# A change to a kernel

A Trainium2 kernel in raw Bass for eight cores. Each change is traced through the code before it is run; then its result is given, and at the end why.

## The inputs

From the reference program:

~~~python
kernel_name = 'mk_prb_d1_jaxref_2048_3d7a72'
def setup_inputs(seed: int = 0):
    np.random.seed(seed)
    _w = jnp.asarray
    def _L0_attn_setup():
        import jax, jax.numpy as jnp
        import numpy as np
        EMBED_DIM = 2048
        NUM_HEADS = 16
        HEAD_DIM = EMBED_DIM // NUM_HEADS
        SCALE = HEAD_DIM ** (-0.5)
        NEG = -9000000000000000.0
        def _act_quant(x):
            s = 127.0 / jnp.clip(jnp.max(jnp.abs(x), axis=-1, keepdims=True), 1e-05)
            return jnp.clip(jnp.round(x * s), -128.0, 127.0) / s
        def _weight_quant(w):
            s = 1.0 / jnp.clip(jnp.mean(jnp.abs(w)), 1e-05)
            return jnp.clip(jnp.round(w * s), -1.0, 1.0) / s
        def _bitlinear(x, w):
            xq = x + jax.lax.stop_gradient(_act_quant(x) - x)
            wq = w + jax.lax.stop_gradient(_weight_quant(w) - w)
            return jnp.einsum('bnc,oc->bno', xq, wq)
        key = jax.random.key(seed)
        k1, k2, k3 = jax.random.split(key, 3)
        x = jax.random.normal(k1, (2, 2048, EMBED_DIM), dtype=jnp.float32)
        w_qkv = jax.random.normal(k2, (3 * EMBED_DIM, EMBED_DIM), dtype=jnp.float32) * EMBED_DIM ** (-0.5)
        w_proj = jax.random.normal(k3, (EMBED_DIM, EMBED_DIM), dtype=jnp.float32) * EMBED_DIM ** (-0.5)
        return {'x': x, 'w_qkv': w_qkv, 'w_proj': w_proj}
    _L0_attn_in = _L0_attn_setup()
    def _L0_ffn_setup():
        import jax, jax.numpy as jnp
        import numpy as np
        EPS_LN = 1e-05
        EPS_ACT = 1e-05
        EPS_W = 1e-08
        def _layer_norm(x):
            mu = jnp.mean(x, axis=-1, keepdims=True)
            xc = x - mu
            var = jnp.mean(xc * xc, axis=-1, keepdims=True)
            return xc * jax.lax.rsqrt(var + EPS_LN)
        def _activation_quant(x):
            scale = 127.0 / jnp.clip(jnp.max(jnp.abs(x), axis=-1, keepdims=True), EPS_ACT)
            return jnp.clip(jnp.round(x * scale), -128, 127) / scale
        def _weight_quant(w):
            scale = jnp.clip(jnp.mean(jnp.abs(w)), EPS_W)
            return jnp.clip(jnp.round(w / scale), -1, 1) * scale
        def _bitlinear(x, w, b):
            xn = _layer_norm(x)
            xq = _activation_quant(xn)
            wq = _weight_quant(w)
            return jnp.einsum('bsd,fd->bsf', xq, wq) + b
        key = jax.random.key(seed)
        k1, k2, k3, k4, k5 = jax.random.split(key, 5)
        d_model, d_ff = (2048, 8192)
        B, S = (4, 2048)
        x = jax.random.normal(k1, (B, S, d_model), dtype=jnp.float32)
        lim1 = 1.0 / np.sqrt(d_model)
        lim2 = 1.0 / np.sqrt(d_ff)
        w1 = jax.random.uniform(k2, (d_ff, d_model), jnp.float32, -lim1, lim1)
        b1 = jax.random.uniform(k3, (d_ff,), jnp.float32, -lim1, lim1)
        w2 = jax.random.uniform(k4, (d_model, d_ff), jnp.float32, -lim2, lim2)
        b2 = jax.random.uniform(k5, (d_model,), jnp.float32, -lim2, lim2)
        return {'x': x, 'w1': w1, 'b1': b1, 'w2': w2, 'b2': b2}
    _L0_ffn_in = _L0_ffn_setup()
    _d = {
        "L0_attn_x": _L0_attn_in["x"],
        "L0_attn_w_qkv": _L0_attn_in["w_qkv"],
        "L0_attn_w_proj": _L0_attn_in["w_proj"],
        "L0_ffn_w1": _L0_ffn_in["w1"],
        "L0_ffn_b1": _L0_ffn_in["b1"],
        "L0_ffn_w2": _L0_ffn_in["w2"],
        "L0_ffn_b2": _L0_ffn_in["b2"],
    }
    _x0 = _d["L0_attn_x"]
    _d["L0_attn_x"] = jax.random.normal(jax.random.fold_in(jax.random.key(seed), 1), (4, 2048, 2048), dtype=_x0.dtype)
    del _x0
    return _d
~~~

## The kernel

This version passes the check below. Parts that the changes do not touch are left out, as marked.

~~~python
import contextlib
import numpy as np
import ml_dtypes
import concourse.bass as bass
import concourse.mybir as mybir
# ... lines 6 to 12 stand in the diff
P = 128
C = 2048
F = 8192
H = 16
NOWN = 1024
TALL = 2048
CC = C // P
FC = F // P
NT = NOWN // P
NG = 8
LNEPS = 1.0e-5
ACTEPS = 1.0e-5
MAGIC = 12582912.0
# ... lines 26 to 30 left out
NSLOT = NG * 16
NA = 48
N1 = 64
NPJ = 16
N2 = 64
LASTUNIT = (3, 5, 9, 11, 19, 19)
# ... lines 37 to 40 left out
        self.sem = nc.alloc_semaphore(name)
        self.n = 0
        self.before = before.get(name, {}) if before else None
        self.named = book.setdefault(name, {})
    def up(self, key=None, by=1):
        self.n += by
        if key is not None:
            self.named[key] = self.n
        return by
    def at(self, key):
        return 1 if self.before is None else self.before[key]
class Ring:
# ... lines 53 to 55 left out
    def sem(self, k):
        return self.sems[k % self.n]
    def full(self, k):
        return 16 * (k // self.n + 1)
def nblk(i):
    return 2 * i + 2
def slot_of(sg):
    g, s = divmod(sg, 16)
# ... lines 64 to 66 left out
def chunks(u):
    return range(32 * (u - 4) // 28, 32 * (u - 3) // 28) if u >= 4 else range(0)
# ... lines 69 to 74 stand in the diff
    return (2, 3, 0, 1) if k < 4 else (0, 1)
def xbank(k, j, hh):
    return (8 * k if k < 4 else 32 + 4 * (k - 4)) + 2 * kinds(k).index(j) + hh
def xitem(i):
    k, r = divmod(i, 8) if i < 32 else (4 + (i - 32) // 4, (i - 32) % 4)
# ... lines 80 to 88 left out
def build_once(before):
# ... lines 90 to 103 left out
    o_d = nc.dram_tensor("o_d", [NOWN, C], BF16, kind="Internal")
# ... lines 105 to 109 left out
    def ring(name, n):
        return Ring(nc, name, n)
# ... lines 112 to 116 left out
    idb = const("idb", P, BF16, 2)
    idf = const("idf", P, F32, 4)
    ones = const("ones", P, F32, 4)
    msk = const("msk", 2 * P, BF16, 2)
    dg = const("dg", 512, F32, 4)
    kc = const("kc", 2, F32, 4)
# ... lines 123 to 133 left out
    wsc = const("wsc", 24, F32, 4)
    qs = const("qs", 8, F32, 4)
    dqv = const("dqv", 16, F32, 4)
    dq1 = const("dq1", 8, F32, 4)
    dqp = const("dqp", 8, F32, 4)
# ... lines 139 to 143 left out
    qst = const("qst", 32, F32, 4)
    hsum = const("hsum", 128, F32, 4)
    hsq = const("hsq", 128, F32, 4)
# ... lines 147 to 149 left out
    def at(name, cols, dt, kb):
        return nc.alloc_sbuf_tensor_at(name, [P, cols], dt, offset=MAP + int(kb * KB))
    xqT = at("xqT", CC * TALL, BF16, 0)
    kT = [at(f"kT{i}", TALL, BF16, 64 + 4 * i) for i in range(4)]
    qT = [at(f"qT{i}", NOWN, BF16, 80 + 2 * i) for i in range(4)]
    vv = [at(f"vv{i}", 16 * 256, BF16, 88 + 8 * i) for i in range(2)]
    pr = [at(f"pr{i}", 2048, BF16, 104 + 4 * i) for i in range(2)]
# ... lines 157 to 164 stand in the diff
    xlate = [at(f"xlate{i}", C, F32, (72, 96, 192, 184)[i]) for i in range(4)]
    xs = [xring[n % 6] for n in range(12)] + xlate
    xqb = [at(f"xqb{i}", C, BF16, 104 + 4 * i) for i in range(2)]
    yf = [at(f"yf{i}", C, F32, (112, 128)[i]) for i in range(2)]
# ... lines 169 to 181 stand in the diff
    ar = [at(f"ar{i}", 512, F32, 176 + 2 * i) for i in range(4)]
    qb = [at(f"qb{i}", 2048, BF16, 184 + 4 * i) for i in range(2)]
# ... lines 184 to 193 stand in the diff
        xT = [st.enter_context(nc.psum_tensor(f"xT{i}", [P, 1024], BF16)) for i in range(5)]
    with contextlib.ExitStack() as st:
        st.enter_context(nc.psum_tensor("xT_again", [P, 2560], F32))
        bcp = st.enter_context(nc.psum_tensor("bcp", [P, 512], F32))
        st.enter_context(nc.psum_tensor("ac_again", [P, 512], F32))
        scp = st.enter_context(nc.psum_tensor("scp", [P, 512], F32))
    with contextlib.ExitStack() as st:
# ... lines 201 to 203 left out
        ac = [st.enter_context(nc.psum_tensor(f"ac{i}", [P, 512], F32)) for i in range(2)]
    with contextlib.ExitStack() as st:
        bk = [st.enter_context(nc.psum_tensor(f"bk{i}", [P, 512], F32)) for i in range(8)]
    with contextlib.ExitStack() as st:
        st.enter_context(nc.psum_tensor("bk_again", [P, 2048], F32))
        bt = [st.enter_context(nc.psum_tensor(f"bt{i}", [P, 1024], BF16)) for i in range(4)]
    ld_const = sig("ld_const")
    ld_x = ring("ld_x", 8)
# ... lines 212 to 223 stand in the diff
    ld_hq = ring("ld_hq", 16)
    ld_xr = ring("ld_xr", 4)
    ld_hd = ring("ld_hd", 16)
    st_acc = ring("st_acc", 4)
    ld_acc = ring("ld_acc", 8)
    st_out = ring("st_out", 8)
    v_small = sig("v_small")
# ... lines 231 to 233 left out
    v_tern = sig("v_tern")
# ... lines 235 to 237 left out
    v_z = sig("v_z")
    v_run = sig("v_run")
    v_qp = sig("v_qp")
    v_hq = sig("v_hq")
    v_acc = sig("v_acc")
    v_out = sig("v_out")
    a_sum = sig("a_sum")
# ... lines 245 to 247 left out
    a_o = sig("a_o")
    a_h = sig("a_h")
    a_sq = sig("a_sq")
    a_qy = sig("a_qy")
    a_hs = sig("a_hs")
    a_hy = sig("a_hy")
    a_xp = sig("a_xp")
# ... lines 255 to 257 left out
    p_sc = sig("p_sc")
    p_u = sig("p_u")
# ... lines 260 to 262 left out
    p_f = sig("p_f")
    p_xp = sig("p_xp")
# ... lines 265 to 269 left out
    def piece_src(n):
        if n < NA:
            return wa[n, :, :]
        if n < NA + N1:
            return w1[n - NA, :, :]
# ... lines 275 to 287 stand in the diff
            s.dma_start(out=idb[:, :], in_=ident_b[:, :]).then_inc(ld_const.sem, ld_const.up(None, 16))
# ... lines 289 to 313 stand in the diff
            for b in range(2 * NT):
                s.wait_ge(st_hq.sem(b), st_hq.full(b))
# ... lines 316 to 318 left out
            for n in range(NA + 88, NA + N1 + NPJ + N2):
                load_piece(n)
        @block.gpsimd
        def _(g):
            def load_x(n):
                t = tiles(n // 2)[n % 2]
                g.dma_start(out=xs[n][:, :], in_=x_all[t * P:(t + 1) * P, :]).then_inc(ld_x.sem(n), 16)
# ... lines 326 to 338 left out
            g.wait_ge(a_sum.sem, a_sum.at(43))
# ... lines 340 to 342 left out
            g.wait_ge(a_sum.sem, a_sum.at(44))
            load_x(15)
            def store_o(gr):
# ... lines 346 to 352 stand in the diff
                    g.wait_ge(v_xq.sem, v_xq.at((7, 1)))
# ... lines 354 to 362 stand in the diff
                g.dma_start(out=b1s[f % 2][:, :], in_=b1[:, f * 512:(f + 1) * 512]).then_inc(ld_b1.sem(f), 16)
# ... lines 364 to 380 stand in the diff
            g.wait_ge(a_sq.sem, a_sq.at(127))
# ... lines 382 to 384 left out
            def store_acc(u):
                g.wait_ge(v_acc.sem, v_acc.at(u))
                g.dma_start(out=acc_d[u, :, :], in_=ar[u % 4][:, :]).then_inc(st_acc.sem(u), 16)
# ... lines 388 to 448 left out
            for t in range(NT):
                g.wait_ge(st_out.sem(24 + t), st_out.full(24 + t))
        @block.vector
        def _(v):
            def tern_half(n, h):
                lo, hi = h * 1024, (h + 1) * 1024
                if n < NA:
                    col = 0
                    if h == 0 and n >= 6:
                        v.wait_ge(p_u.sem, p_u.at((n // 6 - 1, LASTUNIT[n % 6])))
# ... lines 459 to 465 stand in the diff
                else:
                    col = 3
                    m = n - NA - N1 - NPJ
                    if h == 0 and m < 4:
                        v.wait_ge(p_f.sem, p_f.at((18, 7)))
                    elif h == 0 and m % 16 == 3:
                        v.wait_ge(p_f2.sem, p_f2.at(m // 16 * NT - 1))
                    elif h == 0:
# ... lines 474 to 482 stand in the diff
            def wscale_sum(col, lo, hi):
                v.wait_ge(a_sum.sem, a_sum.at(hi - 1))
                v.reduce_sum(wsc[:, 12 + col:13 + col], cs[:, lo:hi],
                             axis=AX).then_inc(v_small.sem, v_small.up(("wsum", col)))
            def wscale_fin(col, src, count, eps):
                v.wait_ge(p_sc.sem, p_sc.at(col))
                v.tensor_scalar(wsc[:, col:col + 1], src, 1.0 / count, eps, ALU.mult,
                                ALU.max).then_inc(v_small.sem, v_small.up())
                v.wait_ge(v_small.sem, v_small.n)
                v.reciprocal(wsc[:, 4 + col:5 + col], wsc[:, col:col + 1]).then_inc(
                    v_small.sem, v_small.up(("wsc", col)))
                v.wait_ge(v_small.sem, v_small.n)
            v.memset(kc[:, 0:1], MAGIC).then_inc(v_small.sem, v_small.up())
            v.memset(kc[:, 1:2], LNEPS).then_inc(v_small.sem, v_small.up("kc"))
            v.memset(ones[:, :], 1.0).then_inc(v_small.sem, v_small.up("ones"))
# ... lines 498 to 659 left out
            def pT_copy(sg, b):
# ... lines 661 to 663 left out
                if b == 0 and sg >= 2:
# ... lines 665 to 670 stand in the diff
                    pT_copy(sg - 2, 1)
                if sg < NSLOT:
                    gr, hd, i = slot_of(sg)
                    if sg == 80:
                        wscale_sum(1, NA, NA + N1)
# ... lines 676 to 681 stand in the diff
                    v.tensor_reduce(mx[:, sg % 2:sg % 2 + 1], sp_[:, 0:nblk(i) * P], op=ALU.max, axis=AX,
                                    negate=True).then_inc(v_nb.sem, v_nb.up())
                    v.wait_ge(v_nb.sem, v_nb.n)
                    v.tensor_tensor(nb[:, sg % 2:sg % 2 + 1], mx[:, sg % 2:sg % 2 + 1], qs[:, i:i + 1],
                                    ALU.mult).then_inc(v_nb.sem, v_nb.up(sg))
                if 1 <= sg <= NSLOT:
                    pT_copy(sg - 1, 0)
                    v.wait_ge(a_exp.sem, a_exp.at(sg - 1))
                    if sg >= 5:
                        v.wait_ge(a_o.sem, a_o.at(sg - 5))
                    v.reciprocal(rinv[:, (sg - 1) % 4:(sg - 1) % 4 + 1],
                                 rsum[:, (sg - 1) % 4:(sg - 1) % 4 + 1]).then_inc(v_nb.sem, v_nb.up(("ri", sg - 1)))
                if g < 7:
# ... lines 695 to 734 stand in the diff
                                ALU.mult).then_inc(v_small.sem, v_small.up())
                v.wait_ge(v_small.sem, v_small.n)
                v.reciprocal(qst[:, 16 + q:17 + q], qst[:, 8 + q:9 + q]).then_inc(
# ... lines 738 to 758 stand in the diff
            v.tensor_reduce(hst[:, 0:8], bass.AP(rmx, 0, [[NT * 512, P], [512, NT], [1, 512]]), op=ALU.max,
                            axis=AX).then_inc(v_small.sem, v_small.up())
            v.tensor_reduce(hst[:, 8:16], bass.AP(rmn, 0, [[NT * 512, P], [512, NT], [1, 512]]), op=ALU.min,
                            axis=AX).then_inc(v_small.sem, v_small.up())
            v.wait_ge(a_sq.sem, a_sq.at(127))
            v.tensor_reduce(hst[:, 16:24], bass.AP(hsum, 0, [[128, P], [16, NT], [1, 16]]), op=ALU.add,
                            axis=AX).then_inc(v_small.sem, v_small.up())
            v.tensor_reduce(hst[:, 24:32], bass.AP(hsq, 0, [[128, P], [16, NT], [1, 16]]), op=ALU.add,
                            axis=AX).then_inc(v_small.sem, v_small.up())
            v.wait_ge(v_small.sem, v_small.n)
            v.tensor_scalar(hst[:, 16:24], hst[:, 16:24], 1.0 / F, None, ALU.mult).then_inc(
# ... lines 770 to 802 left out
            v.tensor_scalar(dq2[:, 0:8], hst[:, 104:112], wsc[:, 3:4], None, ALU.mult).then_inc(
                v_small.sem, v_small.up("dq2"))
            v.tensor_scalar(dqp[:, 0:8], qst[:, 8:16], wsc[:, 2:3], None, ALU.mult).then_inc(
                v_small.sem, v_small.up("dqp"))
            v.wait_ge(v_small.sem, v_small.n)
            def hq_quant(c):
# ... lines 809 to 811 left out
                v.tensor_scalar(qq[c % 2][:, :], qy[c % 2][:, :], MAGIC, MAGIC, ALU.add,
                                ALU.subtract).then_inc(v_hq.sem, v_hq.up(c))
            def acc_evac(u):
                o, t = divmod(u, NT)
# ... lines 816 to 822 stand in the diff
                for c in chunks(u):
                    hq_quant(c)
                tern_half(NA + 4 * (17 + o) + t // 2, t % 2)
# ... lines 826 to 828 left out
            def out_evac(o):
                for t in range(NT):
# ... lines 831 to 833 left out
                    v.scalar_tensor_tensor(ao[t][:, :], bk[t][:, :], dq2[:, t:t + 1], ao[t][:, :],
                                           ALU.mult, ALU.add).then_inc(v_out.sem, v_out.up(k))
# ... lines 836 to 842 left out
        def _(a):
            def piece_sum(n, buf, sem, full):
                a.wait_ge(sem, full)
                a.activation(buf[:, :], buf[:, :], AF.Abs,
                             accum_out=cs[:, n:n + 1]).then_inc(a_sum.sem, a_sum.up(n))
# ... lines 848 to 886 left out
            a.wait_ge(v_small.sem, v_small.at("kc"))
# ... lines 888 to 895 left out
            def qv_evac(gr, j):
                u = 20 * gr + upos(gr, j)
                a.wait_ge(p_u.sem, p_u.at((gr, j)))
                if j < 12:
                    hd, ch = (0, j - 4) if j < 6 else (1, j - 10)
                    a.activation(qT[2 * (gr % 2) + hd][:, ch * 512:(ch + 1) * 512], ac[u % 2][:, :], AF.Copy,
                                 scale=1.0).then_inc(a_qv.sem, a_qv.up((gr, j)))
# ... lines 903 to 920 left out
            sum_b(0)
# ... lines 922 to 927 stand in the diff
                    gr, hd, i = slot_of(sg)
# ... lines 929 to 933 left out
                    a.activation(pr[sg % 2][:, 0:nblk(i) * P], sp_[:, 0:nblk(i) * P], AF.Exp,
                                 bias=nb[:, sg % 2:sg % 2 + 1], scale=qs[:, i:i + 1],
                                 accum_out=rsum[:, sg % 4:sg % 4 + 1]).then_inc(a_exp.sem, a_exp.up(sg))
                if sg >= 2:
# ... lines 938 to 941 left out
                    if so % 16 == 0 and gr >= 2:
# ... lines 943 to 984 stand in the diff
            def load_h(c):
# ... lines 986 to 989 left out
                else:
                    a.dma_start(out=ql[c // 2 % 2][:, :],
                                in_=h_d[t * P:(t + 1) * P, q * 2048:(q + 1) * 2048]).then_inc(ld_h.sem(c // 2), 16)
            def h_scaled(c):
# ... lines 994 to 999 left out
                else:
                    a.wait_ge(ld_h.sem(c // 2), ld_h.full(c // 2))
                    src = ql[c // 2 % 2]
                a.activation(qy[c % 2][:, :], src[:, :], AF.Identity, bias=hst[:, 120 + t:121 + t],
# ... lines 1004 to 1009 stand in the diff
            a.wait_ge(v_small.sem, v_small.at("hvar"))
            a.activation(hst[:, 56:64], hst[:, 48:56], AF.Sqrt, bias=kc[:, 1:2], scale=1.0).then_inc(
# ... lines 1012 to 1015 left out
            for c in range(32):
# ... lines 1017 to 1024 left out
                for hh in range(2):
                    a.wait_ge(p_hT.sem, p_hT.at((c, hh)))
                    dst = hqT[q][t] if q < 2 else qb[c // 2 % 2]
                    a.activation(dst[:, hh * 1024:(hh + 1) * 1024], bt[2 * (c % 2) + hh][:, :], AF.Copy,
                                 scale=1.0).then_inc(a_hT.sem, a_hT.up((c, hh)))
# ... lines 1030 to 1032 left out
        def _(te):
            te.wait_ge(ld_const.sem, ld_const.at("all"))
            te.wait_ge(v_small.sem, v_small.at("ones"))
# ... lines 1036 to 1054 left out
            te.wait_ge(v_small.sem, v_small.at(("wsum", 0)))
# ... lines 1056 to 1060 left out
            def acc_free(u):
                gr, j = divmod(u, 20)
                if gr == 0:
                    j = FIRST[j]
                if j < 4 or 6 <= j < 10:
                    te.wait_ge(v_k.sem, v_k.at((gr, j)))
                else:
                    te.wait_ge(a_qv.sem, a_qv.at((gr, j)))
# ... lines 1069 to 1135 left out
            def attn_v(sg):
# ... lines 1137 to 1141 left out
                if sg >= 1:
                    te.wait_ge(a_o.sem, a_o.at(sg - 1))
                for q in range(n):
                    m = te.matmul(op[:, 0:P], pT[sg % 2][:, q * P:(q + 1) * P],
# ... lines 1146 to 1151 stand in the diff
                    acc_free(118)
                    te.wait_ge(v_small.sem, v_small.at(("wsum", 1)))
# ... lines 1154 to 1159 stand in the diff
                    probs_t(sg - 1, 0)
                if sg >= 2:
                    attn_v(sg - 2)
# ... lines 1163 to 1179 stand in the diff
                    te.wait_ge(a_xp.sem, a_xp.at((q - 1, 1)))
# ... lines 1181 to 1221 stand in the diff
                    te.wait_ge(a_xp.sem, a_xp.at((t, 1)))
# ... lines 1223 to 1229 stand in the diff
                for c in chunks(u):
                    hq_t(c)
            for o in range(4):
                for k in range(16):
                    n = 16 * o + k
                    te.wait_ge(v_tern.sem, v_tern.at((NA + N1 + NPJ + n, 1)))
                    for e in range(4):
                        fc = 4 * k + e
                        q = fc // 16
# ... lines 1239 to 1245 stand in the diff
                                te.wait_ge(v_out.sem, v_out.at((o - 1) * NT + t))
                            if o == 0 and q >= 2 and fc % 16 == 0:
                                te.wait_ge(ld_hq.sem((q - 2) * NT + t), 16)
                            m = te.matmul(bk[t][:, :], hqT[q][t][:, (fc % 16) * P:(fc % 16 + 1) * P],
                                          w2q[n % 4][:, e * 512:(e + 1) * 512],
# ... lines 1251 to 1253 left out
                            elif e == 3 and t == NT - 1:
# ... lines 1255 to 1264 left out
    idb = np.eye(P).astype(ml_dtypes.bfloat16)
# ... lines 1266 to 1310 left out
~~~

## The check

Each version is built for the chip and then run in the instruction-level simulator with its race detector on. The run must end, and the outputs must be finite and agree with the reference within bounds. A version can fail by a data race, a semaphore race, a deadlock, NaN or inf, wrong values, a read of memory that it has not written, or a refusal by the build. The simulator fills memory that was never written with NaN and refuses most reads of bytes that still belong to an earlier tile. The race detector takes semaphore waits and drains, with what follows from them, as order. Queue order serves between TensorE's matmuls and transposes, except in the row-tile case below; on another engine it does not order a compute instruction's write after an earlier compute instruction's read, whatever the distance. It also counts as data races, when nothing orders them, two engines on one PSUM bank and 32-partition quadrant, reads included; two matmuls from different row tiles of one tiling mode into one bank and quadrant; and two Pool instructions in which different Q7 cores both read or both write the same 16 partitions, the cores being counted from each operand's start partition. A wait on an engine's compute instruction covers its earlier compute instructions. Most reads of SBUF or PSUM bytes last written under another tensor's name are refused, padding included.

## Change 1, to the kernel above

~~~diff
--- before.py
+++ after.py
@@ -6,7 +6,7 @@
 from concourse.bass_utils import run_bass_kernel_spmd
 F32 = mybir.dt.float32
 BF16 = mybir.dt.bfloat16
-I32 = mybir.dt.int32
+I16 = mybir.dt.int16
 AF = mybir.ActivationFunctionType
 ALU = mybir.AluOpType
 AX = mybir.AxisListType.X
@@ -69,6 +69,15 @@
 def part_of(c):
     b, even = c // 2, c % 2 == 0
     return (b // NT if even else 2 + b // NT), b % NT
+def early(s):
+    return range(16 * (s - 2) // 14, 16 * (s - 1) // 14) if s >= 2 else range(0)
+def early_gelu(s):
+    return range(early(s).start // 2 * 2 - 2, early(s).start // 2 * 2) if (
+        s >= 3 and early(s).start // 2 > early(s - 1).start // 2) else range(0)
+NS1 = 98
+LATE = N1 + NPJ + N2 - NS1
+def late_sum(u):
+    return [m for m in range(LATE) if 22 + 2 * m == u]
 def tiles(k):
     return (4 * k, 4 * k + 2) if k < 4 else (4 * k - 15, 4 * k - 13)
 def kinds(k):
@@ -157,8 +166,8 @@
     pT = [at(f"pT{i}", 2048, BF16, 112 + 4 * i) for i in range(2)]
     bck = at("bck", TALL, F32, 120)
     wq = [at(f"wq{i}", 2048, BF16, 128 + 4 * i) for i in range(6)]
+    wqn = [at(f"wqn{i}", 2048, I16, 128 + 4 * i) for i in range(6)]
     ws = [at(f"ws{i}", 2048, F32, 152 + 8 * i) for i in range(3)]
-    wi = [at(f"wi{i}", 2048, I32, 152 + 8 * i) for i in range(3)]
     ss = [at(f"ss{i}", 2048, F32, 176 + 8 * i) for i in range(2)]
     os_ = [at(f"os{i}", NT * 256, BF16, 192 + 4 * i) for i in range(2)]
     xring = [at(f"xring{i}", C, F32, (64, 72, 80, 88, 96, 192)[i]) for i in range(6)]
@@ -169,13 +178,15 @@
     xq1 = [at(f"xq1_{i}", C, BF16, 136 + 4 * i) for i in range(2)]
     xq1T = [at(f"xq1T{i}", C, BF16, 144 + 4 * i) for i in range(2)]
     xf = [at(f"xf{t}", C, BF16, 4 * t) for t in range(NT)]
-    wr = [at(f"wr{i}", CC * 512, BF16, 32 + 16 * i) for i in range(2)]
+    wr = [at(f"wr{i}", CC * 512, BF16, (128, 48)[i]) for i in range(2)]
+    wrn = [at(f"wrn{i}", CC * 512, I16, (128, 48)[i]) for i in range(2)]
     ql = [at(f"ql{i}", C, BF16, 64 + 4 * i) for i in range(2)]
     qy = [at(f"qy{i}", C, F32, 72 + 8 * i) for i in range(2)]
     qq = [at(f"qq{i}", C, BF16, 88 + 4 * i) for i in range(2)]
+    sz = [at(f"sz{i}", 2048, F32, (192, 80)[i]) for i in range(2)]
     xp = [at(f"xp{t}", C, BF16, 96 + 4 * t) for t in range(NT)]
-    rmx = at("rmx", NT * 512, BF16, 128)
-    rmn = at("rmn", NT * 512, BF16, 136)
+    rmx = at("rmx", NT * 512, BF16, 32)
+    rmn = at("rmn", NT * 512, BF16, 40)
     hr = [at(f"hr{i}", 512, BF16, 144 + i) for i in range(4)]
     b1s = [at(f"b1s{i}", 512, F32, 148 + 2 * i) for i in range(2)]
     zz = [at(f"zz{i}", 512, F32, 176 + 2 * i) for i in range(8)]
@@ -184,10 +195,11 @@
     xr = [at(f"xr{i}", 512, F32, 48 + 2 * i) for i in range(4)]
     b2s = [at(f"b2s{i}", 512, F32, 56 + 2 * i) for i in range(2)]
     ao = [at(f"ao{i}", 512, F32, 176 + 2 * i) for i in range(8)]
-    w2q = [at(f"w2q{i}", 2048, BF16, 32 + 4 * i) for i in range(4)]
+    w2q = [at(f"w2q{i}", 2048, BF16, 128 + 4 * i) for i in range(4)]
+    w2n = [at(f"w2n{i}", 2048, I16, 128 + 4 * i) for i in range(4)]
     def hq_at(q, t):
         if q == 1:
-            return 128 + 4 * t if t < 6 else 192 + 4 * (t - 6)
+            return (32, 36, 40, 44, 144, 148, 192, 196)[t]
         return (0, 0, 64, 96)[q] + 4 * t
     hqT = [[at(f"hqT{q}_{t}", 2048, BF16, hq_at(q, t)) for t in range(NT)] for q in range(4)]
     with contextlib.ExitStack() as st:
@@ -212,12 +224,13 @@
     ld_sum = ring("ld_sum", 5)
     ld_w = ring("ld_w", 3)
     ld_sum2 = ring("ld_sum2", 2)
+    ld_sum3 = ring("ld_sum3", 2)
     st_xf = ring("st_xf", 2)
     ld_xf = ring("ld_xf", 8)
     st_o = ring("st_o", 2)
     ld_b1 = ring("ld_b1", 2)
     ld_b2 = ring("ld_b2", 2)
-    ld_o = ring("ld_o", 2)
+    ld_o = ring("ld_o", 1)
     st_h = ring("st_h", 4)
     ld_h = ring("ld_h", 2)
     st_hq = ring("st_hq", 2)
@@ -275,13 +288,13 @@
         if n < NA + N1 + NPJ:
             return wp[n - NA - N1, :, :]
         return w2[n - NA - N1 - NPJ, :, :]
-    def piece_dst(n, lo, hi):
+    def piece_dst(n, lo, hi, rounded=False):
         if n < NA:
-            return wq[n % 6][:, lo:hi]
+            return (wqn if rounded else wq)[n % 6][:, lo:hi]
         if n < NA + N1 + NPJ:
             f, k = divmod(n - NA, 4)
-            return wr[f % 2][:, k * 2048 + lo:k * 2048 + hi]
-        return w2q[(n - NA - N1 - NPJ) % 4][:, lo:hi]
+            return (wrn if rounded else wr)[f % 2][:, k * 2048 + lo:k * 2048 + hi]
+        return (w2n if rounded else w2q)[(n - NA - N1 - NPJ) % 4][:, lo:hi]
     with nc.Block() as block:
         @block.sync
         def _(s):
@@ -289,25 +302,23 @@
             s.dma_start(out=idf[:, :], in_=ident_f[:, :]).then_inc(ld_const.sem, ld_const.up(None, 16))
             s.dma_start(out=msk[:, :], in_=mask[:, :]).then_inc(ld_const.sem, ld_const.up("all", 16))
             for n in range(NA):
-                if n == 0:
-                    s.wait_ge(ld_x.sem(1), ld_x.full(1))
                 if n >= 5:
                     s.wait_ge(a_sum.sem, a_sum.at(n - 5))
                 dst = (ws + ss)[n % 5]
                 s.dma_start(out=dst[:, :], in_=wa[(n + 3) % NA, :, :]).then_inc(ld_sum.sem(n), 16)
             def load_piece(n):
-                s.wait_ge(v_tern.sem, v_tern.at((n - 3, 1)))
+                s.wait_ge(v_tern.sem, v_tern.at(("read", n - 3, 1)))
                 s.dma_start(out=ws[n % 3][:, :], in_=piece_src(n)).then_inc(ld_w.sem(n), 16)
             for n in range(3, NA):
                 load_piece(n)
-            for n in range(NA, NA + 3):
+            for n in range(NA, NA + 7):
                 load_piece(n)
             s.wait_ge(p_u.sem, p_u.at((7, 19)))
             s.wait_ge(st_xf.sem(6), st_xf.full(6))
             s.wait_ge(st_xf.sem(7), st_xf.full(7))
             for t in range(NT):
                 s.dma_start(out=xf[t][:, :], in_=xf_d[t, :, :]).then_inc(ld_xf.sem(t), 16)
-            for n in range(NA + 3, NA + 84):
+            for n in range(NA + 7, NA + 84):
                 load_piece(n)
             s.wait_ge(p_f.sem, p_f.at((19, 7)))
             s.wait_ge(a_hT.sem, a_hT.at((31, 1)))
@@ -346,7 +357,7 @@
                 g.wait_ge(a_o.sem, a_o.at(16 * gr + 15))
                 g.dma_start(out=bass.AP(o_d, gr * 256, [[C, P], [P * C, NT], [1, 256]]),
                             in_=os_[gr % 2][:, :]).then_inc(st_o.sem(gr), 16)
-            for n in range(N1 + NPJ + N2):
+            for n in range(NS1):
                 if n == 0:
                     g.wait_ge(a_sum.sem, a_sum.at(43))
                 elif n == 1:
@@ -354,9 +365,8 @@
                 else:
                     g.wait_ge(a_sum.sem, a_sum.at(NA + n - 2))
                 g.dma_start(out=ss[n % 2][:, :], in_=piece_src(NA + n)).then_inc(ld_sum2.sem(n), 16)
-                if n >= 34 and (n - 34) % 16 == 0:
-                    store_o((n - 34) // 16)
-            store_o(7)
+                if n >= 28 and n % 14 == 0:
+                    store_o(n // 14 - 2)
             def load_b1(f):
                 if f >= 2:
                     g.wait_ge(v_z.sem, v_z.at((f - 2, 7)))
@@ -364,17 +374,24 @@
             g.wait_ge(p_u.sem, p_u.at((7, 19)))
             load_b1(0)
             load_b1(1)
-            for q in range(2):
-                g.wait_ge(st_o.sem(6 + q), st_o.full(6 + q))
+            store_o(6)
             for u in range(16 * NT):
                 f, t = divmod(u, NT)
                 if t == 1 and 1 <= f < 15:
                     load_b1(f + 1)
-                if t == 0 and 1 <= f <= 8:
-                    q = f - 1
-                    if q >= 2:
-                        g.wait_ge(a_qy.sem, a_qy.at(q - 2))
-                    g.dma_start(out=ql[q % 2][:, :], in_=o_d[q * P:(q + 1) * P, :]).then_inc(ld_o.sem(q), 16)
+                if u == early_gelu(15).stop:
+                    store_o(7)
+                    for q in range(2):
+                        g.wait_ge(st_o.sem(6 + q), st_o.full(6 + q))
+                if t == 0 and 3 <= f <= 10:
+                    q = f - 3
+                    if q >= 1:
+                        g.wait_ge(a_qy.sem, a_qy.at(q - 1))
+                    g.dma_start(out=ql[0][:, :], in_=o_d[q * P:(q + 1) * P, :]).then_inc(ld_o.sem(q), 16)
+                for m in late_sum(u + 3):
+                    if m >= 2:
+                        g.wait_ge(a_sum.sem, a_sum.at(NA + NS1 + m - 2))
+                    g.dma_start(out=sz[m % 2][:, :], in_=piece_src(NA + NS1 + m)).then_inc(ld_sum3.sem(m), 16)
                 g.wait_ge(a_h.sem, a_h.at(u))
                 g.dma_start(out=h_d[t * P:(t + 1) * P, f * 512:(f + 1) * 512],
                             in_=hr[u % 4][:, :]).then_inc(st_h.sem(u), 16)
@@ -459,7 +476,9 @@
                 elif n < NA + N1 + NPJ:
                     col = 1 if n < NA + N1 else 2
                     f = (n - NA) // 4
-                    if h == 0 and f < 2:
+                    if f == 0 and h == 0:
+                        v.wait_ge(p_u.sem, p_u.at((7, LASTUNIT[n - NA])))
+                    elif h == 0 and f < 2:
                         v.wait_ge(p_u.sem, p_u.at((7, 19)))
                     elif h == 0:
                         v.wait_ge(p_f.sem, p_f.at((f - 2, 7)))
@@ -474,9 +493,9 @@
                         v.wait_ge(p_w2.sem, p_w2.at(m - 4))
                 if h == 0 and n >= 3:
                     v.wait_ge(ld_w.sem(n), ld_w.full(n - 3))
-                near = wi[n % 3][:, lo:hi]
+                near = piece_dst(n, lo, hi, True)
                 v.tensor_scalar(near, ws[n % 3][:, lo:hi], wsc[:, 4 + col:5 + col], 1.0, ALU.mult,
-                                ALU.min).then_inc(v_tern.sem, v_tern.up())
+                                ALU.min).then_inc(v_tern.sem, v_tern.up(("read", n, h)))
                 v.wait_ge(v_tern.sem, v_tern.n)
                 v.tensor_scalar(piece_dst(n, lo, hi), near, -1.0, None,
                                 ALU.max).then_inc(v_tern.sem, v_tern.up((n, h)))
@@ -665,6 +684,28 @@
                     v.wait_ge(p_o.sem, p_o.at(sg - 2))
                 v.tensor_copy(pT[sg % 2][:, b * 1024:b * 1024 + nb_], tp[:, 0:nb_]).then_inc(
                     v_pT.sem, v_pT.up((sg, b)))
+            def z_evac(u):
+                f, t = divmod(u, NT)
+                v.wait_ge(p_f.sem, p_f.at((f, t)))
+                v.wait_ge(ld_b1.sem(f), ld_b1.full(f))
+                if u >= 8:
+                    v.wait_ge(a_sq.sem, a_sq.at(u - 8))
+                else:
+                    v.wait_ge(a_sum.sem, a_sum.at(NA + NS1 - 1))
+                v.scalar_tensor_tensor(zz[u % 8][:, :], (ac[u % 2] if u < 16 else bk[(u - 16) % 6])[:, :], dq1[:, t:t + 1], b1s[f % 2][:, :],
+                                       ALU.mult, ALU.add).then_inc(v_z.sem, v_z.up((f, t)))
+            def run_ext(u):
+                f, t = divmod(u, NT)
+                v.wait_ge(a_h.sem, a_h.at(u))
+                tm = rmx[:, t * 512:(t + 1) * 512]
+                tn = rmn[:, t * 512:(t + 1) * 512]
+                if f == 0:
+                    v.tensor_copy(tm, hr[u % 4][:, :]).then_inc(v_run.sem, v_run.up())
+                    v.tensor_copy(tn, hr[u % 4][:, :]).then_inc(v_run.sem, v_run.up(u))
+                else:
+                    v.wait_ge(v_run.sem, v_run.at(u - 8))
+                    v.tensor_tensor(tm, tm, hr[u % 4][:, :], ALU.max).then_inc(v_run.sem, v_run.up())
+                    v.tensor_tensor(tn, tn, hr[u % 4][:, :], ALU.min).then_inc(v_run.sem, v_run.up(u))
             for sg in range(NSLOT + 2):
                 g, s = divmod(sg, 16)
                 if sg >= 2 and nblk(slot_of(sg - 2)[2]) > 8:
@@ -676,6 +717,9 @@
                         wscale_fin(1, ac[0][:, 0:1], float(C * F), 1.0e-8)
                         v.tensor_scalar(dq1[:, 0:8], amq[:, 16:24], wsc[:, 1:2], None,
                                         ALU.mult).then_inc(v_small.sem, v_small.up("dq1"))
+                    if sg == 112:
+                        wscale_sum(2, NA + N1, NA + N1 + NPJ)
+                        wscale_fin(2, ac[0][:, 0:1], float(C * C), 1.0e-5)
                     v.wait_ge(p_s.sem, p_s.at(sg))
                     if sg >= 2:
                         v.wait_ge(a_exp.sem, a_exp.at(sg - 2))
@@ -695,40 +739,24 @@
                     if s % 4 != 3:
                         k = s - s // 4
                         n = 10 + 6 * g + k // 2
-                        if n < NA:
+                        if n < NA + 4:
                             tern_half(n, k % 2)
                     for j in fillers(s):
                         if j < 4 or 6 <= j < 10:
                             k_evac(g + 1, j)
                 elif sg < NSLOT:
-                    tern_half(NA + s // 2, s % 2)
-            wscale_sum(2, NA + N1, NA + N1 + NPJ)
-            wscale_sum(3, NA + N1 + NPJ, 192)
-            wscale_fin(2, ac[0][:, 0:1], float(C * C), 1.0e-5)
-            wscale_fin(3, ac[1][:, 0:1], float(C * F), 1.0e-8)
-            def z_evac(u):
-                f, t = divmod(u, NT)
-                v.wait_ge(p_f.sem, p_f.at((f, t)))
-                v.wait_ge(ld_b1.sem(f), ld_b1.full(f))
-                if u >= 8:
-                    v.wait_ge(a_sq.sem, a_sq.at(u - 8))
-                v.scalar_tensor_tensor(zz[u % 8][:, :], bk[u % 6][:, :], dq1[:, t:t + 1], b1s[f % 2][:, :],
-                                       ALU.mult, ALU.add).then_inc(v_z.sem, v_z.up((f, t)))
-            def run_ext(u):
-                f, t = divmod(u, NT)
-                v.wait_ge(a_h.sem, a_h.at(u))
-                tm = rmx[:, t * 512:(t + 1) * 512]
-                tn = rmn[:, t * 512:(t + 1) * 512]
-                if f == 0:
-                    v.tensor_copy(tm, hr[u % 4][:, :]).then_inc(v_run.sem, v_run.up())
-                    v.tensor_copy(tn, hr[u % 4][:, :]).then_inc(v_run.sem, v_run.up(u))
-                else:
-                    v.wait_ge(v_run.sem, v_run.at(u - 8))
-                    v.tensor_tensor(tm, tm, hr[u % 4][:, :], ALU.max).then_inc(v_run.sem, v_run.up())
-                    v.tensor_tensor(tn, tn, hr[u % 4][:, :], ALU.min).then_inc(v_run.sem, v_run.up(u))
+                    if s < 4:
+                        tern_half(NA + 4 + s, 0)
+                        tern_half(NA + 4 + s, 1)
+                    for u in early(s):
+                        z_evac(u)
+                    if s >= 8:
+                        tern_half(NA + 8 + (s - 8) // 2, s % 2)
+                    for u in early_gelu(s - 1):
+                        run_ext(u)
             def qp_scale(q):
                 v.wait_ge(ld_o.sem(q), ld_o.full(q))
-                v.tensor_reduce(qst[:, q:q + 1], ql[q % 2][:, :], op=ALU.max, axis=AX,
+                v.tensor_reduce(qst[:, q:q + 1], ql[0][:, :], op=ALU.max, axis=AX,
                                 apply_absolute_value=True).then_inc(v_small.sem, v_small.up())
                 v.wait_ge(v_small.sem, v_small.n)
                 v.tensor_scalar(qst[:, 8 + q:9 + q], qst[:, q:q + 1], ACTEPS, 1.0 / 127.0, ALU.max,
@@ -738,21 +766,25 @@
                     v_small.sem, v_small.up(("qp", q)))
             def qp_quant(q):
                 v.wait_ge(a_qy.sem, a_qy.at(q))
-                if q >= 2:
-                    v.wait_ge(p_xp.sem, p_xp.at((q - 2, 1)))
-                v.tensor_scalar(qq[q % 2][:, :], qy[q % 2][:, :], MAGIC, None,
+                if q >= 1:
+                    v.wait_ge(p_xp.sem, p_xp.at((q - 1, 1)))
+                v.tensor_scalar(qq[0][:, :], qy[0][:, :], MAGIC, None,
                                 ALU.subtract).then_inc(v_qp.sem, v_qp.up(q))
-            for u in range(16 * NT):
+            for u in range(early_gelu(13).stop, 14):
+                run_ext(u)
+            for u in range(16, 16 * NT):
                 f, t = divmod(u, NT)
-                if 1 <= f:
-                    tern_half(NA + 4 * (f + 1) + t // 2, t % 2)
-                if 1 <= f <= 8 and t == 1:
-                    qp_scale(f - 1)
-                if 1 <= f <= 8 and t == 5:
-                    qp_quant(f - 1)
+                tern_half(NA + 4 * (f + 1) + t // 2, t % 2)
+                if u == 117:
+                    wscale_sum(3, NA + N1 + NPJ, 192)
+                if u == 120:
+                    wscale_fin(3, bk[6][:, 0:1], float(C * F), 1.0e-8)
+                if 3 <= f <= 10 and t == 1:
+                    qp_scale(f - 3)
+                if 3 <= f <= 10 and t == 7:
+                    qp_quant(f - 3)
                 z_evac(u)
-                if u >= 2:
-                    run_ext(u - 2)
+                run_ext(u - 2)
             run_ext(126)
             run_ext(127)
             v.wait_ge(v_run.sem, v_run.n)
@@ -816,7 +848,7 @@
                 v.wait_ge(p_f.sem, p_f.at((16 + o, t)))
                 if u >= 4:
                     v.wait_ge(st_acc.sem(u - 4), st_acc.full(u - 4))
-                v.tensor_scalar(ar[u % 4][:, :], bk[(u + 2) % 4][:, :], dqp[:, t:t + 1], None,
+                v.tensor_scalar(ar[u % 4][:, :], bk[u % 4][:, :], dqp[:, t:t + 1], None,
                                 ALU.mult).then_inc(v_acc.sem, v_acc.up(u))
             for u in range(32):
                 o, t = divmod(u, NT)
@@ -922,6 +954,20 @@
             a.wait_ge(v_small.sem, v_small.at("dqv2"))
             qv_evac(0, 18)
             qv_evac(0, 19)
+            def gelu(u):
+                f, t = divmod(u, NT)
+                a.wait_ge(v_z.sem, v_z.at((f, t)))
+                if u >= 4:
+                    a.wait_ge(st_h.sem(u - 4), st_h.full(u - 4))
+                    a.wait_ge(v_run.sem, v_run.at(u - 4))
+                    a.wait_ge(a_sq.sem, a_sq.at(u - 4))
+                a.activation(hr[u % 4][:, :], zz[u % 8][:, :], AF.Gelu, bias=0.0, scale=1.0,
+                             accum_out=hsum[:, t * 16 + f:t * 16 + f + 1]).then_inc(a_h.sem, a_h.up(u))
+            def square(u):
+                f, t = divmod(u, NT)
+                a.wait_ge(a_h.sem, a_h.at(u))
+                a.activation(zz[u % 8][:, :], hr[u % 4][:, :], AF.Square, bias=0.0, scale=1.0,
+                             accum_out=hsq[:, t * 16 + f:t * 16 + f + 1]).then_inc(a_sq.sem, a_sq.up(u))
             for sg in range(NSLOT + 2):
                 g, s = divmod(sg, 16)
                 if sg < NSLOT:
@@ -943,42 +989,34 @@
                         a.wait_ge(st_o.sem(gr - 2), st_o.full(gr - 2))
                     a.activation(os_[gr % 2][:, i * 256 + hd * P:i * 256 + hd * P + P], op[:, 0:P], AF.Copy,
                                  scale=rinv[:, so % 4:so % 4 + 1]).then_inc(a_o.sem, a_o.up(so))
-                if sg < NSLOT:
-                    for n in range(1 + 143 * sg // 128, 1 + 143 * (sg + 1) // 128):
+                if sg < 112:
+                    for n in range(1 + (NS1 - 1) * sg // 112, 1 + (NS1 - 1) * (sg + 1) // 112):
                         sum_b(n)
                 if g < 7:
                     for j in fillers(s):
                         if 4 <= j < 6 or j >= 10:
                             qv_evac(g + 1, j)
-            def gelu(u):
-                f, t = divmod(u, NT)
-                a.wait_ge(v_z.sem, v_z.at((f, t)))
-                if u >= 4:
-                    a.wait_ge(st_h.sem(u - 4), st_h.full(u - 4))
-                    a.wait_ge(v_run.sem, v_run.at(u - 4))
-                    a.wait_ge(a_sq.sem, a_sq.at(u - 4))
-                a.activation(hr[u % 4][:, :], zz[u % 8][:, :], AF.Gelu, bias=0.0, scale=1.0,
-                             accum_out=hsum[:, t * 16 + f:t * 16 + f + 1]).then_inc(a_h.sem, a_h.up(u))
-            def square(u):
-                f, t = divmod(u, NT)
-                a.wait_ge(a_h.sem, a_h.at(u))
-                a.activation(zz[u % 8][:, :], hr[u % 4][:, :], AF.Square, bias=0.0, scale=1.0,
-                             accum_out=hsq[:, t * 16 + f:t * 16 + f + 1]).then_inc(a_sq.sem, a_sq.up(u))
+                elif sg < NSLOT:
+                    for u in early_gelu(s):
+                        gelu(u)
+                        square(u)
             def qp_scaled(q):
                 a.wait_ge(v_small.sem, v_small.at(("qp", q)))
-                if q >= 2:
-                    a.wait_ge(v_qp.sem, v_qp.at(q - 2))
-                a.activation(qy[q % 2][:, :], ql[q % 2][:, :], AF.Identity, bias=kc[:, 0:1],
+                if q >= 1:
+                    a.wait_ge(v_qp.sem, v_qp.at(q - 1))
+                a.activation(qy[0][:, :], ql[0][:, :], AF.Identity, bias=kc[:, 0:1],
                              scale=qst[:, 16 + q:17 + q]).then_inc(a_qy.sem, a_qy.up(q))
-            for u in range(16 * NT):
+            for u in range(early_gelu(15).stop, 16 * NT):
                 f, t = divmod(u, NT)
                 gelu(u)
                 square(u)
-                if 1 <= f <= 8 and t == 2:
-                    qp_scaled(f - 1)
-                if 2 <= f <= 9 and t == 0:
+                for m in late_sum(u):
+                    piece_sum(NA + NS1 + m, sz[m % 2], ld_sum3.sem(m), ld_sum3.full(m))
+                if 3 <= f <= 10 and t == 2:
+                    qp_scaled(f - 3)
+                if 4 <= f <= 11 and t == 5:
                     for hh in range(2):
-                        q = f - 2
+                        q = f - 4
                         a.wait_ge(p_xp.sem, p_xp.at((q, hh)))
                         a.activation(xp[q][:, hh * 1024:(hh + 1) * 1024], bt[2 + hh][:, :], AF.Copy,
                                      scale=1.0).then_inc(a_xp.sem, a_xp.up((q, hh)))
@@ -1004,6 +1042,7 @@
                              scale=hst[:, 112 + t:113 + t]).then_inc(a_hy.sem, a_hy.up(c))
             for q in range(4):
                 a.wait_ge(st_h.sem(124 + q), st_h.full(124 + q))
+            a.wait_ge(a_sum.sem, a_sum.at(191))
             for c in range(0, 8):
                 if c < 4 or c % 2 == 0:
                     load_h(c)
@@ -1146,6 +1185,27 @@
                                   vv[gr % 2][:, q * 256 + hd * P:q * 256 + hd * P + P],
                                   start=(q == 0), stop=(q == n - 1))
                 m.then_inc(p_o.sem, p_o.up(sg))
+            def ffn_unit(u):
+                f, t = divmod(u, NT)
+                if u < 2:
+                    te.wait_ge(v_small.sem, v_small.at(("wsc", 2)))
+                elif u < 16:
+                    te.wait_ge(v_z.sem, v_z.at(divmod(u - 2, NT)))
+                elif u < 22:
+                    if u == 21:
+                        te.wait_ge(a_o.sem, a_o.at(NSLOT - 1))
+                else:
+                    te.wait_ge(v_z.sem, v_z.at(divmod(u - 6, NT)))
+                if f == 0:
+                    te.wait_ge(ld_xf.sem(t), ld_xf.full(t))
+                acc = ac[u % 2] if u < 16 else bk[(u - 16) % 6]
+                for cc in range(CC):
+                    if t == 0 and cc % 4 == 0:
+                        te.wait_ge(v_tern.sem, v_tern.at((NA + 4 * f + cc // 4, 1)))
+                    m = te.matmul(acc[:, :], xf[t][:, cc * P:(cc + 1) * P],
+                                  wr[f % 2][:, cc * 512:(cc + 1) * 512],
+                                  start=(cc == 0), stop=(cc == CC - 1))
+                m.then_inc(p_f.sem, p_f.up((f, t)))
             for sg in range(NSLOT + 2):
                 g, s = divmod(sg, 16)
                 if sg == 80:
@@ -1154,6 +1214,12 @@
                     te.matmul(ac[0][:, 0:1], ones[:, :], wsc[:, 13:14], start=True, stop=True).then_inc(
                         p_sc.sem, p_sc.up(1))
                     te.wait_ge(v_small.sem, v_small.at(("wsc", 1)))
+                if sg == 112:
+                    acc_free(158)
+                    acc_free(159)
+                    te.wait_ge(v_small.sem, v_small.at(("wsum", 2)))
+                    te.matmul(ac[0][:, 0:1], ones[:, :], wsc[:, 14:15], start=True, stop=True).then_inc(
+                        p_sc.sem, p_sc.up(2))
                 if sg < NSLOT:
                     scores(sg)
                 if 1 <= sg <= NSLOT:
@@ -1163,17 +1229,11 @@
                 if g < 7:
                     for j in fillers(s):
                         unit(g + 1, j)
+                elif sg < NSLOT:
+                    for u in early(s):
+                        ffn_unit(u)
                 if 1 <= sg <= NSLOT and nblk(slot_of(sg - 1)[2]) > 8:
                     probs_t(sg - 1, 1)
-            acc_free(158)
-            acc_free(159)
-            te.wait_ge(v_small.sem, v_small.at(("wsum", 3)))
-            te.matmul(ac[0][:, 0:1], ones[:, :], wsc[:, 14:15], start=True, stop=True).then_inc(
-                p_sc.sem, p_sc.up(2))
-            te.matmul(ac[1][:, 0:1], ones[:, :], wsc[:, 15:16], start=True, stop=True).then_inc(
-                p_sc.sem, p_sc.up(3))
-            te.wait_ge(a_o.sem, a_o.at(NSLOT - 1))
-            te.wait_ge(v_small.sem, v_small.at(("wsc", 3)))
             def xp_t(q):
                 te.wait_ge(v_qp.sem, v_qp.at(q))
                 if q >= 1:
@@ -1181,41 +1241,36 @@
                 for hh in range(2):
                     for e in range(8):
                         m = te.transpose(bt[2 + hh][:, e * P:(e + 1) * P],
-                                         qq[q % 2][:, (8 * hh + e) * P:(8 * hh + e + 1) * P], idb[:, :])
+                                         qq[0][:, (8 * hh + e) * P:(8 * hh + e + 1) * P], idb[:, :])
                     m.then_inc(p_xp.sem, p_xp.up((q, hh)))
             def hq_t(c):
                 te.wait_ge(v_hq.sem, v_hq.at(c))
                 if c >= 2:
                     te.wait_ge(a_hT.sem, a_hT.at((c - 2, 1)))
                 elif c == 0:
-                    te.wait_ge(v_z.sem, v_z.at((15, 5)))
+                    te.wait_ge(v_z.sem, v_z.at((15, 3)))
                 else:
                     te.wait_ge(a_xp.sem, a_xp.at((7, 1)))
+                    te.wait_ge(v_small.sem, v_small.at(("wsc", 3)))
                 for hh in range(2):
                     for e in range(8):
                         m = te.transpose(bt[2 * (c % 2) + hh][:, e * P:(e + 1) * P],
                                          qq[c % 2][:, (8 * hh + e) * P:(8 * hh + e + 1) * P], idb[:, :])
                     m.then_inc(p_hT.sem, p_hT.up((c, hh)))
-            for f in range(16):
-                for t in range(NT):
-                    u = f * NT + t
-                    if u >= 6:
-                        te.wait_ge(v_z.sem, v_z.at(divmod(u - 6, NT)))
-                    if f == 0:
-                        te.wait_ge(ld_xf.sem(t), ld_xf.full(t))
-                    for cc in range(CC):
-                        if t == 0 and cc % 4 == 0:
-                            te.wait_ge(v_tern.sem, v_tern.at((NA + 4 * f + cc // 4, 1)))
-                        m = te.matmul(bk[u % 6][:, :], xf[t][:, cc * P:(cc + 1) * P],
-                                      wr[f % 2][:, cc * 512:(cc + 1) * 512],
-                                      start=(cc == 0), stop=(cc == CC - 1))
-                    m.then_inc(p_f.sem, p_f.up((f, t)))
-                    if 1 <= f <= 8 and t == 7:
-                        xp_t(f - 1)
+            for u in range(16, 16 * NT):
+                f, t = divmod(u, NT)
+                if u == 119:
+                    te.wait_ge(a_xp.sem, a_xp.at((7, 1)))
+                    te.wait_ge(v_small.sem, v_small.at(("wsum", 3)))
+                    te.matmul(bk[6][:, 0:1], ones[:, :], wsc[:, 15:16], start=True, stop=True).then_inc(
+                        p_sc.sem, p_sc.up(3))
+                ffn_unit(u)
+                if 4 <= f <= 11 and t == 3:
+                    xp_t(f - 4)
             for u in range(4 * NT):
                 o, t = divmod(u, NT)
                 if u < 4:
-                    te.wait_ge(v_z.sem, v_z.at((15, (2, 3, 6, 7)[u])))
+                    te.wait_ge(v_z.sem, v_z.at((15, 4 + u)))
                 else:
                     te.wait_ge(v_acc.sem, v_acc.at(u - 4))
                 if o == 0:
@@ -1223,7 +1278,7 @@
                 for cc in range(CC):
                     if t == 0 and cc % 4 == 0:
                         te.wait_ge(v_tern.sem, v_tern.at((NA + 4 * (16 + o) + cc // 4, 1)))
-                    m = te.matmul(bk[(u + 2) % 4][:, :], xp[t][:, cc * P:(cc + 1) * P],
+                    m = te.matmul(bk[u % 4][:, :], xp[t][:, cc * P:(cc + 1) * P],
                                   wr[o % 2][:, cc * 512:(cc + 1) * 512],
                                   start=(cc == 0), stop=(cc == CC - 1))
                 m.then_inc(p_f.sem, p_f.up((16 + o, t)))
@@ -1239,7 +1294,7 @@
                         for t in range(NT):
                             if fc == 0 and o == 0:
                                 if t < 4:
-                                    te.wait_ge(v_acc.sem, v_acc.at((30, 31, 28, 29)[t]))
+                                    te.wait_ge(v_acc.sem, v_acc.at(28 + t))
                                 else:
                                     te.wait_ge(a_hT.sem, a_hT.at((30 + (t - 4) // 2, t % 2)))
                             elif fc == 0:
~~~

### Trace

1. The diff, in its order.
 - `I32` becomes `I16`. `early`, `early_gelu`, `NS1 = 98`, `LATE` and `late_sum` are new.
 - `wi` goes; `wqn`, `wrn` and `w2n` are int16 names over `wq`, `wr` and `w2q`.
 - `wr[0]` moves from 32 to 128 KiB, `rmx`/`rmn` to 32/40, `w2q` to 128. `sz` is new at 192 and 80. `hq_at(1, t)` changes.
 - `ld_sum3` is new, and `ld_o` shrinks to one semaphore.
 - SP: the `ld_x` wait goes, `load_piece` waits on a "read" key, and the xf loads come after piece NA+6.
 - Pool: the sum loop shortens to `range(NS1)`, `store_o` calls are rescheduled, and late sums are loaded into `sz`.
 - Vector: ternary goes in place, `z_evac`/`run_ext` run inside group 7, and scale 2 is formed at sg 112 and scale 3 at u 117 to 120.
 - ACT: sums spread over sg < 112, early gelu/square, late sums.
 - PE: `ffn_unit`, with banks `ac[u % 2]` for u < 16 and `bk[(u - 16) % 6]` afterwards. Projection banks become `bk[u % 4]`.

2. In-place ternary. The first `tensor_scalar` writes `wqn`; after `v.wait_ge(v_tern.sem, v_tern.n)` the second reads `wqn` and writes `wq`, and PE reads `wq`. Is any read under a foreign name? Each read names the last writer. Both types are 2 bytes wide and the overlap is exact. The `ws` slot is free after the first op, which is what `("read", n - 3, 1)` signals. Closed.

3. `wr[0]` at 128 to 144 lies over `wq[0..3]`. In group 6, n = 10+36+k//2 reaches 48 to 51, and quarter k covers `wq[k]`, last used by unit `(7, LASTUNIT[k])`. The line `p_u.at((7, LASTUNIT[n - NA]))` waits for exactly that, with the same phase as n = 12 in group 0. `wr[1]` and `rmx`/`rmn` lie over `xqT`. Vector passes `p_u.at((7, 19))` at piece 52, s = 0, before writing either. Closed.

4. PSUM. Units 16 to 20 write banks 0 to 4 with no explicit wait, and u = 21 (bank 5) waits `a_o.at(NSLOT - 1)`. The attention bank layout is in left-out lines, so which bank the output tile has is not visible. Units 122 and 123 use banks 4 and 5, and `hq_t(0)` waits `(15, 3)`. Units 124 to 127 use banks 0 to 3, and projection u waits `(15, 4 + u)`. The final stage takes bank t, for t < 4, after `v_acc.at(28 + t)`. Bank 6 for scale 3 follows `a_xp.at((7, 1))`, and `hq_t(1)` waits `wsc 3`. These agree.

5. Pool's rescheduled stores: are all eight still issued? Old: `n >= 34 and (n - 34) % 16 == 0` over 144 trips gives n = 34, 50, 66, 82, 98, 114, 130, so groups 0 to 6, then `store_o(7)`. New: `for n in range(NS1)` with `if n >= 28 and n % 14 == 0: store_o(n // 14 - 2)`. The trips are n = 28 (group 0), 42 (1), 56 (2), 70 (3) and 84 (4). The next multiple is 98, where 98//14 - 2 = 5, but `range(98)` ends at n = 97. After the loop come `store_o(6)`, and inside the unit loop `store_o(7)` at `u == early_gelu(15).stop`.

6. Could group 5 be stored by another line? The hunks run from the body of `store_o` to the unit loop, with only the printed wait and b1 DMA lines between them. The later left-out Pool lines follow a loop that waits for group 7. So no `store_o(5)` precedes the waits below.

7. Who waits for group 5? `st_o = ring("st_o", 2)`, with `full(k)` = 16 * (k // 2 + 1). Odd groups share semaphore 1, and `full(5)` = 48. Stores 1 and 3 bring it to 32. ACT, at so = 112 (gr = 7, so % 16 == 0), runs `a.wait_ge(st_o.sem(gr - 2), st_o.full(gr - 2))`, that is, semaphore 1 >= 48. The only other increment on that semaphore comes from `store_o(7)`, whose first line waits `a_o.at(16 * gr + 15)` = a_o(127). ACT issues a_o(127) only after a_o(112), which stands behind this wait. That is a cycle: ACT waits for a store that waits for ACT.

8. Does anything free it? Each store adds 16 on completion, as the Trainium skill's DMA page states, so 32 cannot become 48. Even past ACT, Pool's own `st_o.full(7)` = 64 would see 48. PE then stops at `attn_v(113)` on `a_o.at(112)`, and Vector and SP stop behind it.

9. Remaining places, briefly. `sz[0]` over `os_` is loaded from Pool u = 19, after the st_o waits at u = 14 (early(15) starts at 14, so `early_gelu(15)` = 12, 13). `hqT` over `sz[0]` is covered by `a_sum.at(191)`. Late sums run m = 0 to 45, u = 22 to 112, before the sum at u = 117. With one `ql`/`qy`/`qq` buffer, the waits at q - 1 match.

10. Weighing. The unseen bank layout leaves only a possible race, at units that are issued after slot 112 and never reached. The lost `store_o(5)` stops ACT at slot 112 on every schedule, before any output is written. The forecast is a hang, with ACT on `st_o` semaphore 1 at 32 of 48.

Verdict before the run: it deadlocks (chance of passing: 3 in 100).

### Result

The version deadlocked.

~~~text
DeadlockException: Deadlock detected!
simulate(): machine quiescent with 5 timeline(s) still parked — deadlock:
  Core 0: ACT waits for PL, PL waits for ACT.
  Core 0: ACT is stuck at I-8453 (EventSemaphore, just before kernel.py:990): st_o1 (Sem132) is 32 and must be >= 48. PL I-1038 (DMACopy, kernel.py:358) would add 16, but comes 31 instructions after I-1007, where PL is stuck.
  Core 0: PL is stuck at I-1007 (EventSemaphore, just before kernel.py:396): a_h (Sem221) is 0 and must be >= 1. ACT I-8470 (Activation, kernel.py:964) would add 1, but comes 17 instructions after I-8453, where ACT is stuck; 127 more instructions would add to it.
  Core 0: SP is stuck at I-451 (EventSemaphore, just before kernel.py:311): v_tern (Sem206) is 224 and must be >= 227. DVE I-4478 (TensorScalarPtr, kernel.py:497) would add 1, but comes 103 instructions after I-4375, where DVE is stuck; 543 more instructions would add to it.
  Core 0: PE is stuck at I-17500 (EventSemaphore, just before kernel.py:1184): a_o (Sem220) is 112 and must be >= 113. ACT I-8454 (Activation, kernel.py:990) would add 1, but comes 1 instruction after I-8453, where ACT is stuck; 15 more instructions would add to it.
  Core 0: DVE is stuck at I-4375 (EventSemaphore, just before kernel.py:695): p_f (Sem235) is 1 and must be >= 2. PE I-17520 (Matmult, kernel.py:1205) would add 1, but comes 20 instructions after I-17500, where PE is stuck; 158 more instructions would add to it.
~~~

## Trying a fix

Steps 5 to 8 found this fault: ACT at I-8453 wants `st_o1` at 48, it stands at 32, and PL I-1038, the group 7 store, lies behind PL's own `a_h` wait at I-1007. The repair must supply `store_o(5)` before `load_b1`, where nothing waits on group 7.

~~~diff
--- before.py
+++ after.py
@@ -368,4 +368,5 @@
                 if n >= 28 and n % 14 == 0:
                     store_o(n // 14 - 2)
+            store_o(5)
             def load_b1(f):
                 if f >= 2:
~~~

Pool ends its 98 sum loads around ACT's slot 109, when `a_o` 95 is already due, so group 5 is stored before ACT needs it at slot 114. Semaphore 1 then reaches 48, and 64 after group 7. All eight groups are issued once. The risk is what the deadlock hid: units 16 to 20 on banks whose attention use is in left-out lines, and the moved buffers. The printed waits look consistent. Chance of passing: 77 in 100.

The patched version passed the check.

The run confirms the repair: `store_o(5)` is issued once, after the last of the 98 sum loads, and no second fault showed; the patched version was not run on a chip. The place chosen is not the only one, as "must" suggests: between the sum loop and the unit loop the call would also serve after `load_b1(0)` and `load_b1(1)`. The patch cures the fault and gives up no part of the change; the printed lines show no other group left out. The forecast's doubt about the banks of units 16 to 20 rested on left-out lines.

## Why change 1 failed

The deciding rule comes from the code's own counts: a wait for at least `full(k)` needs `k // 2 + 1` stores on that semaphore to complete, here store 5 as well as stores 1 and 3. Before the change, 144 trips fired groups 0 to 6, the last at n = 130, and `store_o(7)` stood after the loop. After it, 98 trips fire groups 0 to 4, later lines issue 6 and 7, and no line issues 5. A chip would hang too: the Trainium skill's page on debugging hangs lists an unsatisfiable set of semaphore waits as a cause.

The trace in hindsight. The forecast was right, and by the real cause. Steps 5 to 7 decided it: the five trips 28 to 84, the missing group 5, and 32 against 48 all recount correctly.

Step 7 closes the cycle through `a_o(127)` in `store_o(7)`. That is true of the code, but Pool parks earlier, at `a_h` >= 1 for u = 0.

Step 4 says units 16 to 20 write "with no explicit wait". Unit 16 has t = 0 and waits on `v_tern`; that wait names no bank.

Step 4's doubt about the attention banks rested on left-out lines. The patched version keeps those lines, and its run showed no race; no chip run settles it.

To carry over. When a loop is shortened and calls inside it are fired by a modulus of the trip number, list every trip that fires up to the new end and check each group that a later semaphore wait counts on.
